# A change to a kernel

A Trainium2 kernel in raw Bass. Each change is traced through the code before it is run; then its result is given, and at the end why.

## The inputs

From the reference program:

~~~python
kernel_name = 'mk_seq_preln_d1_jaxref_r8_515cb0'
~~~

The reference program's inputs, by name, type and shape:

~~~text
L0_attn_x: float32 [8, 512, 256]
L0_attn_Wq: float32 [256, 256]
L0_attn_bq: float32 [256]
L0_attn_Wk: float32 [64, 256]
L0_attn_bk: float32 [64]
L0_attn_Wv: float32 [64, 256]
L0_attn_bv: float32 [64]
L0_attn_Wo: float32 [256, 256]
L0_attn_bo: float32 [256]
L0_ffn_gate_w: float32 [64, 256]
L0_ffn_gu_w: float32 [64, 128, 256]
L0_ffn_dp_w: float32 [64, 256, 64]
L0_ffn_sh_gate_w: float32 [64, 256]
L0_ffn_sh_up_w: float32 [64, 256]
L0_ffn_sh_down_w: float32 [256, 64]
L0_ffn_sh_gate1_w: float32 [1, 256]
~~~

## The kernel

This version passes the check below. Parts that the changes do not touch are left out, as marked.

~~~python
from contextlib import ExitStack
import numpy as np
import concourse.bass as bass
from concourse import mybir
F32 = mybir.dt.float32
F32R = mybir.dt.float32r
BF16 = mybir.dt.bfloat16
I32 = mybir.dt.int32
U32 = mybir.dt.uint32
ALU = mybir.AluOpType
ACT = mybir.ActivationFunctionType
AX = mybir.AxisListType
P = 128
BATCH, SEQ, D = 8, 512, 256
HEADS, KV_HEADS, HEAD_D = 16, 4, 16
KV_D = KV_HEADS * HEAD_D
QK_D = D + KV_D
QKV_D = D + 2 * KV_D
PAIRS_OF_HEADS = HEADS // 2
TILES = SEQ // P
TOKENS = BATCH * SEQ
ALL_TILES = TOKENS // P
KC = D // P
EXPERTS, INNER, TOP = 64, 64, 8
GU = 2 * INNER
SHARED = 2 * INNER + 1
ROUTED = TOKENS * TOP
BLOCKS = ROUTED // P + EXPERTS
ROW = D + 3 * TOP
C_IDX, C_RW, C_DST = D, D + TOP, D + 2 * TOP
EPS = 1e-5
MASKED = -1e30
SKIP = 65536.0
C_IDENT, C_MASK1, C_MASK2, C_TRI, C_PIDX = 0, P, 2 * P, 3 * P, 4 * P
C_COS = 5 * P
C_SIN = C_COS + TILES * 8
C_NSIN = C_SIN + TILES * 8
C_BQKV = C_NSIN + TILES * 8
C_BO = C_BQKV + QKV_D
C_BLK = C_BO + D
C_DSTC = C_BLK + BLOCKS
C_DIGIT = C_DSTC + ALL_TILES * TOP
C_END = C_DIGIT + 4
def held(value):
    return max(value, 0) if isinstance(value, int) else value
def build(nc, x, const, wqkv, wo, wroute, wgu, wdp, wshd, out):
    rows_d = nc.dram_tensor("rows_d", (BLOCKS * P, ROW), F32, kind="Internal").ap()
    res_d = nc.dram_tensor("res_d", (ROUTED, D), F32, kind="Internal").ap()
    x2_d = nc.dram_tensor("x2_d", (TOKENS, D + SHARED), F32, kind="Internal").ap()
    x_v = x.rearrange("b (t p) h -> (b t) p h", p=P)
    x2_v = x2_d.rearrange("(t p) h -> t p h", p=P)
    with ExitStack() as top:
        sem = lambda n: top.enter_context(nc.semaphore(n))
        ksb = lambda n, s, d: top.enter_context(nc.sbuf_tensor(n, s, d))
        cst = ksb("cst", [P, C_END], F32)
        shd_w = ksb("shd_w", [INNER, D], F32)
        taken = ksb("taken", [EXPERTS, BLOCKS], F32)
        ident = cst[:, C_IDENT:C_IDENT + P]
        met_pe, met_dve, met_pool = sem("waits_met_pe"), sem("waits_met_dve"), sem("waits_met_pool")
        with ExitStack() as ctx:
            sb = lambda n, s, d: ctx.enter_context(nc.sbuf_tensor(n, s, d))
            ps = lambda n, s: ctx.enter_context(nc.psum_tensor(n, s, F32))
            two = lambda n, s, d: [sb(f"{n}{k}", s, d) for k in range(2)]
            wqkv_s = sb("wqkv_s", [P, KC, QKV_D], F32)
            wo_s = sb("wo_s", [P, KC, D], F32)
# ... lines 66 to 86 left out
            ks = sb("ks", [P, KV_HEADS, 2, 4, 32], F32R)
# ... lines 88 to 142 left out
            BLANKS = 8
            PIECE = BLOCKS // BLANKS
            def blanks_for(b):
                blocks = (b + 1) * SEQ * TOP // P + EXPERTS - 1
                return min(BLANKS, -(-blocks // PIECE))
            UNIT = 5
            SLOTS = PAIRS_OF_HEADS * UNIT
            PRE_AT, PRE_EVERY, PRE_PARTS = 2, 9, 11
            POST_AT, POST_EVERY, POST_PARTS = 11, 7, 8
            SCATTER_AT = 12
            def beat(steps, h, par, pre=True, main=True, behind=True, late=True):
                nxt = (h, 1) if par == 0 else (h + 1, 0)
                prv = (h, 0) if par == 1 else (h - 1, 1)
                for slot in range(SLOTS):
# ... lines 157 to 173 left out
                    steps["products"](*ago, s)
            def program(eng, steps):
                for name in ("main", "pre", "post", "route", "scatter", "products"):
                    steps.setdefault(name, lambda *a: None)
# ... lines 178 to 189 left out
                beat(steps, half, 0, pre=False, main=False)
                beat(steps, half, 1, pre=False, main=False, behind=False)
            block = ctx.enter_context(nc.Block())
            @block.sync
            def _(sp):
                sp.dma_start(cst[:], const).then_inc(s_const, 16)
                sp.dma_start(wqkv_s[:], wqkv).then_inc(s_const, 16)
                sp.dma_start(wo_s[:], wo).then_inc(s_const, 16)
                sp.dma_start(wroute_s[:], wroute).then_inc(s_const, 16)
                sp.dma_start(shd_w[:], wshd).then_inc(s_const, 16)
                def pre(h, par, t, k):
                    tile = (h * 2 + par) * TILES + t
                    if k == -PRE_AT:
                        sp.wait_ge(s_xn, held(tile - TILES + 1))
                        sp.dma_start(xin[:, t, :], x_v[bass.ds(tile, 1)].rearrange("a p h -> p (a h)")
                                     ).then_inc(s_x[t], 16)
                def post(h, par, t, k):
                    tile = (h * 2 + par) * TILES + t
                    if k == 0:
                        sp.wait_ge(s_xb, held(tile - 1))
                        sp.dma_start(xr[t % 2][:], x_v[bass.ds(tile, 1)].rearrange("a p h -> p (a h)")
                                     ).then_inc(s_xr[t % 2], 16)
                    if k == 7:
                        sp.wait_ge(s_x2, tile + 1)
                        sp.wait_ge(s_pre, tile + 1)
                        sp.dma_start(x2_v[bass.ds(tile, 1)].rearrange("a p h -> p (a h)"), x2[t % 2][:]
                                     ).then_inc(s_x2out[t % 2], 16)
                program(sp, {"pre": pre, "post": post})
                sp.wait_ge(s_x2out[0], 16 * ALL_TILES // 2)
                sp.wait_ge(s_x2out[1], 16 * ALL_TILES // 2)
            @block.gpsimd
            def _(pool):
                pool.memset(blank[:, 0:C_IDX], 0.0)
                pool.memset(blank[:, C_IDX:C_RW], -1.0)
                pool.memset(blank[:, C_RW:ROW], 0.0)
                pool.memset(ones_f[:], 1.0)
                pool.memset(minus_half[:], -0.5)
                pool.memset(col[:], 0.0)
                pool.memset(taken[:], 0.0)
                pool.memset(ks[:].bitcast(F32), 0.0)
                for k in range(2):
                    pool.memset(v1[k][:], 0.0)
                    pool.memset(qs[k][:].bitcast(F32), 0.0)
                    pool.memset(mt[k][:].bitcast(F32), 0.0)
                pool.memset(ones_b[:], 1.0).then_inc(s_memset, 1)
                pool.wait_ge(s_memset, 1)
                for k in range(2):
                    pool.memset(v1[k][:, :, :, 16:17], 1.0)
# ... lines 238 to 240 left out
                last.then_inc(s_memset, 1)
                pool.wait_ge(s_const, 80)
                def pre(h, par, t, k):
                    tile, u = (h * 2 + par) * TILES + t, t % 2
                    if k == 0:
                        pool.wait_ge(s_ln1, tile + 1)
                        pool.sem_inc(met_pool)
                        pool.tensor_scalar(rstd[u][:], mv[u][:, 1:2], EPS, None, ALU.add).then_inc(s_var1, 1)
                        pool.wait_ge(s_var1, tile + 1)
                        pool.tensor_tensor(rstd[u][:], rstd[u][:], minus_half[:], ALU.pow).then_inc(s_rstd1, 1)
                    if k == 4:
                        pool.wait_ge(s_qkv, tile + 1)
                        pool.wait_ge(s_rope, held(tile - 1))
                        heads = qkv[u][:, 0:QK_D].rearrange("p (n a d) -> p n a d", a=2, d=8)
                        sin = lambda c: cst[:, c + 8 * t:c + 8 * t + 8].unsqueeze(1).to_broadcast([P, QK_D // 16, 8])
                        pool.tensor_tensor(rot[u][:, :, 0, :], heads[:, :, 1, :], sin(C_NSIN), ALU.mult)
                        pool.tensor_tensor(rot[u][:, :, 1, :], heads[:, :, 0, :], sin(C_SIN),
                                           ALU.mult).then_inc(s_rot, 1)
                def post(h, par, t, k):
                    tile, u = (h * 2 + par) * TILES + t, t % 2
                    if k == 1:
                        pool.wait_ge(s_xr[u], 16 * ((h * 2 + par) * 2 + t // 2 + 1))
                        pool.wait_ge(s_x2, held(tile - 1))
                        pool.tensor_tensor(xb[u][:], xr[u][:], cst[:, C_BO:C_BO + D], ALU.add).then_inc(s_xb, 1)
                    if k == 3:
                        pool.wait_ge(s_ln2, tile + 1)
                        pool.sem_inc(met_pool)
                        pool.tensor_scalar(rstd2[u][:], mv2[u][:, 1:2], EPS, None, ALU.add).then_inc(s_var2, 1)
                        pool.wait_ge(s_var2, tile + 1)
                        pool.tensor_tensor(rstd2[u][:], rstd2[u][:], minus_half[:], ALU.pow).then_inc(s_rstd2, 1)
                def route(h, par, k):
                    b = h * 2 + par
                    c = lambda k, n=1: col[:, k:k + n]
                    def chained(ins, step):
                        ins.then_inc(s_pool, 1)
                        pool.wait_ge(s_pool, b * STEPS + step)
                        pool.sem_inc(met_pool)
                    STEPS = 12
# ... lines 279 to 295 left out
                    if k == 4:
                        pool.wait_ge(s_erec, b + 1)
                        pool.tensor_tensor(pay[par][:, :, C_RW:C_RW + TOP], etop[:],
                                           erec[:].to_broadcast([P, TILES, TOP]), ALU.mult).then_inc(s_rw, 1)
                    if k == 5:
                        pool.wait_ge(s_base, b + 1)
                        chained(pool.tensor_tensor(c(10), c(8), c(1), ALU.subtract), 6)
                        chained(pool.tensor_tensor(c(14), c(10), c(2), ALU.subtract), 7)
                        pool.tensor_tensor(diag[:], cst[0:EXPERTS, C_IDENT:C_IDENT + EXPERTS].unsqueeze(1)
                                           .to_broadcast([EXPERTS, 3, EXPERTS]),
                                           c(12, 3).unsqueeze(2).to_broadcast([EXPERTS, 3, EXPERTS]),
                                           ALU.mult).then_inc(s_diag, 1)
                        chained(pool.tensor_tensor(c(9), c(8), c(7), ALU.add), 8)
                        chained(pool.tensor_scalar(c(11), c(7), 0.0, c(14), ALU.is_gt, ALU.mult), 9)
# ... lines 310 to 332 left out
            def _(pe):
# ... lines 334 to 336 left out
                def pre(h, par, t, k):
                    tile, u = (h * 2 + par) * TILES + t, t % 2
                    if k == 2:
                        pe.wait_ge(s_xn, tile + 1)
                        pe.wait_ge(s_split, held(4 * tile - 1))
                        for c in range(KC):
                            last = pe.transpose(psp[:, 0, c * P:(c + 1) * P], xn[u][:, c * P:(c + 1) * P], ident)
                        last.then_inc(s_xnT_ps, 1)
                    if k == 3:
                        pe.wait_ge(s_xnT, tile + 1)
                        pe.wait_ge(s_split, held(4 * tile))
                        for c in range(KC):
                            last = pe.matmul(psp[:, 1, 0:QKV_D], xnT[u][:, c, :], wqkv_s[:, c, :],
                                             start=(c == 0), stop=(c == KC - 1))
                        last.then_inc(s_qkv_ps, 1)
                    if k in (7, 8):
                        if k == 7:
                            pe.wait_ge(s_lo, tile + 1)
                            src = qs[u][:]
                        else:
                            src = ks[:].rearrange("p g a c d -> p (g a) c d")
                        for half in range(2):
                            if k == 8:
                                pe.wait_ge(s_split, 4 * tile + half + 1)
                            for n in range(4):
                                last = pe.transpose(psp[:, half, n * P:(n + 1) * P].bitcast(F32R),
                                                    src[:, 4 * half + n].rearrange("p c d -> p (c d)"), ident_r[:])
                            last.then_inc(s_split_ps, 1)
                def scores(h, par, p, bank, at, i, ab):
                    keys = (i + 1) * P
                    pe.matmul(ps1[:, bank, at:at + keys], qT[par][0:96, p, i * P:(i + 1) * P],
                              kT[par][0:96, 2 * (p // 2) + ab, 0:keys], start=True, stop=False)
                    return pe.matmul(ps1[:, bank, at + i * P:at + keys], ident_b[:], mask1[:],
                                     start=False, stop=True)
                def pass1(h, par, p, s):
                    U = (h * 2 + par) * PAIRS_OF_HEADS + p
# ... lines 373 to 392 left out
                def max_up(h, par, p, beside):
                    U = (h * 2 + par) * PAIRS_OF_HEADS + p
                    pe.wait_ge(s_msplit, U + 1)
                    if beside:
                        pe.wait_ge(s_red, 5 * U + 6)
                    for i in range(TILES):
                        last = pe.transpose(ps1[:, 0, i * P:(i + 1) * P].bitcast(F32R), mt[p % 2][:, i, :], ident_r[:])
                    last.then_inc(s_m_ps, 1)
                def scoresT(h, par, p, bank, at, kt, ab):
                    n = SEQ - kt * P
                    pe.matmul(ps2[:, bank, at:at + n], kT[par][:, 2 * (p // 2) + ab, kt * P:(kt + 1) * P],
                              qT[par][:, p, kt * P:SEQ], start=True, stop=False)
                    return pe.matmul(ps2[:, bank, at:at + P], ident_b[:], mask2[:], start=False, stop=True)
                def pass2(h, par, p, s):
                    U = (h * 2 + par) * PAIRS_OF_HEADS + p
# ... lines 408 to 419 left out
                def main(now, one, two, s):
                    if now:
                        pass1(*now, s)
                    if one and s == 1:
                        max_up(*one, now is not None)
                def products(one, two, s):
                    if s < 2 and two:
                        pass2(*two, s + 3)
                    if s >= 2 and one:
                        pass2(*one, s - 2)
                    if s >= 2 and two and two[2] % 2 == 1:
                        for kt in ((0,), (1,), (2, 3))[s - 2]:
                            pv(*two[0:2], two[2] // 2, kt)
# ... lines 433 to 510 left out
            def _(act):
# ... lines 512 to 514 left out
                def pre(h, par, t, k):
                    b = h * 2 + par
                    tile, u = b * TILES + t, t % 2
                    if k == 2:
                        act.wait_ge(s_xnT_ps, tile + 1)
                        act.wait_ge(s_qkv_ps, held(tile - 1))
                        act.copy(xnT[u][:], psp[:, 0, 0:D].rearrange("p (k n) -> p k n", k=KC)).then_inc(s_xnT, 1)
                    if k == 5:
                        act.wait_ge(s_rope, tile + 1)
                        act.wait_ge(s_split_ps, held(4 * tile))
                        flat = rope[u][:].rearrange("p n a d -> p (n a d)")
                        act.copy(qs[u][:, :, 0:2, :], flat[:, 0:D].rearrange("p (n d) -> p n d", d=32).unsqueeze(2)
                                 .to_broadcast([P, PAIRS_OF_HEADS, 2, 32]))
                        kh = flat[:, D:QK_D].rearrange("p (g d) -> p g d", d=HEAD_D)
                        for ab in range(2):
                            dst = ks[:, :, ab, :, 16 * ab:16 * ab + 16]
                            last = act.copy(dst[:, :, 0, :], kh)
                            last = act.copy(dst[:, :, 2, :], kh)
                        last.then_inc(s_hi, 1)
                    if k in (7, 8):
                        if t == 0 and k == 7:
                            act.wait_ge(s_s2, held(40 * (b - 1)))
                        rows = 96 if k == 7 else P
                        for half in range(2):
                            act.wait_ge(s_split_ps, 4 * tile + 2 * (k - 7) + half + 1)
                            act.copy((qT if k == 7 else kT)[par][0:rows, 4 * half:4 * half + 4, t * P:(t + 1) * P],
                                     psp[0:rows, half, :].bitcast(F32R).rearrange("p (n c) -> p n c", n=4)
                                     ).then_inc(s_split, 1)
                    if k == 10:
                        act.wait_ge(s_qkv, tile + 1)
                        act.wait_ge(s_pv, held(KV_HEADS * (b - 1)))
                        act.copy(v1[par][:, t, :, 0:HEAD_D],
                                 qkv[u][:, QK_D:QKV_D].rearrange("p (g d) -> p g d", d=HEAD_D)).then_inc(s_v, 1)
                def exps(h, par, p, s):
                    b = h * 2 + par
                    U = b * PAIRS_OF_HEADS + p
# ... lines 551 to 555 left out
                def main(now, one, two, s):
# ... lines 557 to 561 left out
                    if s == 1 and one:
                        h, par, p = one
                        act.wait_ge(s_m_ps, (h * 2 + par) * PAIRS_OF_HEADS + p + 1)
                        act.copy(qT[par][96:128, p, :], ps1[96:128, 0, :].bitcast(F32R)).then_inc(s_m, 1)
                    if s == 0 and two and two[2] in (2, 4, 6):
                        take_o(*two[0:2], two[2] // 2 - 1)
                def products(one, two, s):
                    if s < 2 and two:
                        exps(*two, s + 3)
                    if s >= 2 and one:
                        exps(*one, s - 2)
                def take_o(h, par, g):
                    b = h * 2 + par
                    act.wait_ge(s_pv, b * KV_HEADS + g + 1)
                    act.wait_ge(s_o_ps, held(TILES * (b - 1)))
                    act.copy(oT[par][:, g, :], psv[:]).then_inc(s_oT, 1)
                def post(h, par, t, k):
                    tile, u = (h * 2 + par) * TILES + t, t % 2
                    if t == 0 and k == -1:
                        take_o(h, par, KV_HEADS - 1)
                    if k == 2:
                        act.wait_ge(s_yT_ps, tile + 1)
                        act.copy(yT[u][:], psq[:, 0:D].rearrange("p (k n) -> p k n", k=KC)).then_inc(s_yT, 1)
                    if k == 5:
                        act.wait_ge(s_x2T_ps, tile + 1)
                        act.copy(x2T[u][:], psq[:, 0:D].rearrange("p (k n) -> p k n", k=KC)).then_inc(s_x2T, 1)
                    if k == 6:
                        act.wait_ge(s_pre_ps, tile + 1)
                        act.copy(logit[par][:, t, :], psq[:, 0:EXPERTS])
                        act.wait_ge(s_x2out[u], held(16 * ((h * 2 + par) * 2 + t // 2)))
                        act.copy(x2[u][:, D:D + SHARED], psq[:, EXPERTS:EXPERTS + SHARED]).then_inc(s_pre, 1)
                def route(h, par, k):
                    b = h * 2 + par
                    if k == 1:
                        act.wait_ge(s_shift, b + 1)
                        act.activation(etop[:], etop[:], ACT.Exp).then_inc(s_etop, 1)
                    if k == 8:
                        act.wait_ge(s_rank_ps, b + 1)
                        act.copy(thd[:], psq[:, 384:512].rearrange("p (a e) -> p a e", a=2)).then_inc(s_thd, 1)
                program(act, {"pre": pre, "main": main, "products": products, "post": post, "route": route})
            @block.vector
            def _(dve):
                dve.wait_ge(s_const, 80)
                dve.tensor_copy(ident_r[:], ident)
                dve.tensor_copy(ident_b[:], ident)
                dve.tensor_copy(mask1[:], cst[:, C_MASK1:C_MASK1 + P])
                dve.tensor_copy(mask2[:], cst[:, C_MASK2:C_MASK2 + P])
                dve.tensor_copy(tri_b[:], cst[:, C_TRI:C_TRI + P]).then_inc(s_conv, 1)
                dve.wait_ge(s_memset, 2)
                def pre(h, par, t, k):
                    tile, u = (h * 2 + par) * TILES + t, t % 2
                    if k == 0:
                        dve.wait_ge(s_x[t], 16 * (h * 2 + par + 1))
                        dve.bn_stats(stat[u][:], xin[:, t, :]).then_inc(s_stat, 1)
                        dve.wait_ge(s_stat, tile + 1)
                        dve.sem_inc(met_dve)
                        dve.bn_aggr(mv[u][:], stat[u][:]).then_inc(s_ln1, 1)
                    if k == 1:
                        dve.wait_ge(s_rstd1, tile + 1)
                        dve.wait_ge(s_ln1, tile + 1)
                        dve.wait_ge(s_xnT_ps, held(tile - 1))
                        dve.tensor_scalar(xn[u][:], xin[:, t, :], mv[u][:, 0:1], rstd[u][:], ALU.subtract,
                                          ALU.mult).then_inc(s_xn, 1)
                    if k == 3:
                        dve.wait_ge(s_qkv_ps, tile + 1)
                        dve.wait_ge(s_rot, held(tile - 1))
                        dve.wait_ge(s_v, held(tile - 1))
                        dve.tensor_tensor(qkv[u][:], psp[:, 1, 0:QKV_D], cst[:, C_BQKV:C_BQKV + QKV_D],
                                          ALU.add).then_inc(s_qkv, 1)
                    if k == 4:
                        dve.wait_ge(s_qkv, tile + 1)
                        dve.wait_ge(s_hi, held(tile - 1))
                        dve.tensor_tensor(rope[u][:], qkv[u][:, 0:QK_D].rearrange("p (n a d) -> p n a d", a=2, d=8),
                                          cst[:, C_COS + 8 * t:C_COS + 8 * t + 8].unsqueeze(1).unsqueeze(1)
                                          .to_broadcast([P, QK_D // 16, 2, 8]), ALU.mult).then_inc(s_cosd, 1)
                    if k == 5:
                        dve.wait_ge(s_cosd, tile + 1)
                        dve.wait_ge(s_rot, tile + 1)
                        dve.tensor_tensor(rope[u][:], rope[u][:], rot[u][:], ALU.add).then_inc(s_rope, 1)
                    if k == 6:
                        dve.wait_ge(s_hi, tile + 1)
                        flat = rope[u][:].rearrange("p n a d -> p (n a d)")
                        dve.tensor_tensor(qs[u][:, :, 2, :], flat[:, 0:D].rearrange("p (n d) -> p n d", d=32),
                                          qs[u][:, :, 0, :], ALU.subtract)
                        kf = flat[:, D:QK_D].rearrange("p (g d) -> p g d", d=HEAD_D)
                        for ab in range(2):
                            c = slice(16 * ab, 16 * ab + 16)
                            last = dve.tensor_tensor(ks[:, :, ab, 1, c], kf, ks[:, :, ab, 0, c], ALU.subtract)
                        last.then_inc(s_lo, 1)
                def main(now, one, two, s):
# ... lines 652 to 654 left out
                    U, u = (h * 2 + par) * PAIRS_OF_HEADS + p, p % 2
                    def largest(tile, bank, at, n, heads):
                        src = ps1[:, bank, at:at + n]
                        if len(heads) == 2:
                            src = src.rearrange("p (a n) -> p a n", a=2)
                        return dve.tensor_reduce(nmax[u][:, tile, heads[0]:heads[-1] + 1], src, AX.X, ALU.max,
                                                 negate=True)
# ... lines 662 to 675 left out
                def post(h, par, t, k):
                    b = h * 2 + par
                    tile, u = b * TILES + t, t % 2
                    if k == 0:
# ... lines 680 to 684 left out
                        dve.tensor_tensor(yb[u][:].rearrange("p (n d) -> p n d", d=HEAD_D), heads[:, :, 0:HEAD_D],
                                          rden[u][:].unsqueeze(2).to_broadcast([P, HEADS, HEAD_D]),
                                          ALU.mult).then_inc(s_y, 1)
                    if k == 3:
                        dve.wait_ge(s_att_ps, tile + 1)
# ... lines 690 to 758 left out
        with ExitStack() as ctx:
            sb = lambda n, s, d: ctx.enter_context(nc.sbuf_tensor(n, s, d))
            ps = lambda n, s: ctx.enter_context(nc.psum_tensor(n, s, F32))
# ... lines 762 to 768 left out
            R = 4
# ... lines 770 to 790 left out
            ROUNDS = BLOCKS // (2 * R)
# ... lines 792 to 807 left out
            def _(sp):
                half = EXPERTS * KC * GU // 2
                sp.dma_start(wgu_s[:, 0:half], wgu[:, 0:half]).then_inc(e_w, 16)
                sp.dma_start(wgu_s[:, half:], wgu[:, half:]).then_inc(e_w, 16)
                sp.dma_start(wdp_s[0:INNER, :], wdp).then_inc(e_w, 16)
                rows_v = rows_d.rearrange("(j p) r -> j p r", p=P)
                def load(n, k):
                    j = n * (2 * R) + k
                    sp.wait_ge(e_a_ps, held(j - 2 * R + 1))
                    sp.wait_ge(e_pick, held(n * 2 - 1 + k // R))
                    sp.wait_ge(e_in, held(j - 2 * R + 1))
                    sp.dma_start(xg[:, k, :], rows_v[bass.ds(j, 1)].rearrange("a p r -> p (a r)")
                                 ).then_inc(e_x[k], 16)
                rounds(sp, (0, load))
            @block.vector
            def _(dve):
                dve.tensor_scalar(pidx_neg[:], cst[0:EXPERTS, C_PIDX:C_PIDX + P], -1.0, None,
                                  ALU.mult).then_inc(e_neg, 1)
                dve.wait_ge(e_own_ps, 1)
                dve.tensor_copy(owner[:], psA[:, 0, 0:BLOCKS]).then_inc(e_own, 1)
                dve.wait_ge(e_own, 1)
                dve.tensor_tensor(digits[:], owner[0:1, :].rearrange("o (w r) -> o w r", r=4),
                                  cst[0:1, C_DIGIT:C_END].unsqueeze(1).to_broadcast([1, BLOCKS // 4, 4]),
                                  ALU.mult).then_inc(e_words, 1)
                dve.wait_ge(e_words, 1)
                dve.tensor_reduce(words_f[:], digits[:], AX.X, ALU.add).then_inc(e_words, 1)
                dve.wait_ge(e_words, 2)
                dve.tensor_copy(words[:], words_f[:]).then_inc(e_words, 1)
                def pick(n, k):
                    if k % R != 0:
                        return
                    j, m = n * (2 * R) + k, k // R
                    q = n * 2 + m
                    for r in range(R):
                        dve.wait_ge(e_x[k + r], 16 * (n + 1))
                    own = owner[:, bass.ds(j, R)].unsqueeze(2).to_broadcast([P, R, TOP])
                    dve.tensor_tensor(hit[:, m], xg[:, k:k + R, C_IDX:C_IDX + TOP], own,
                                      ALU.is_equal).then_inc(e_hit, 1)
                    dve.wait_ge(e_hit, q + 1)
                    dve.tensor_tensor(hits[:, m], xg[:, k:k + R, C_RW:C_RW + 2 * TOP].rearrange(
                        "p r (a k) -> p r a k", a=2), hit[:, m].unsqueeze(2).to_broadcast([P, R, 2, TOP]),
                        ALU.mult).then_inc(e_hits, 1)
                    dve.wait_ge(e_hits, q + 1)
                    dve.tensor_reduce(picked[:, m], hits[:, m], AX.X, ALU.add).then_inc(e_pick, 1)
                def destine(n, k):
                    if k % R != 0:
                        return
                    m = k // R
                    dve.wait_ge(e_pick, n * 2 + m + 1)
                    for r in range(R):
                        dve.wait_ge(e_out[k + r], 16 * n)
                    dve.tensor_scalar(dst_i[:, k:k + R], picked[:, m, :, 1], SKIP, None, ALU.add).then_inc(e_dst, 1)
                def gated(n, k):
                    j = n * (2 * R) + k
                    dve.wait_ge(e_sg, j + 1)
                    dve.wait_ge(e_pick, n * 2 + k // R + 1)
                    dve.wait_ge(e_c_ps, held(j - 1))
                    dve.scalar_tensor_tensor(out=inner[:, k % 2, 0:INNER], in0=sg[:, k % 2, :],
                                             scalar=picked[:, k // R, k % R, 0:1], in1=psB[:, k % 2, INNER:GU],
                                             op0=ALU.mult, op1=ALU.mult).then_inc(e_in, 1)
                def innerT_copy(n, k):
                    j = n * (2 * R) + k
                    dve.wait_ge(e_c_ps, j + 1)
                    dve.wait_ge(e_d_ps, held(j - 1))
                    dve.tensor_copy(innerT[:, k % 2, :], psC[:, k % 2, 0:P]).then_inc(e_c, 1)
                rounds(dve, (2, innerT_copy), (1, gated), (3, destine), (0, pick))
            @block.scalar
            def _(act):
                def xT_copy(n, k):
                    j = n * (2 * R) + k
                    act.wait_ge(e_a_ps, j + 1)
                    act.wait_ge(e_b_ps, held(j - 1))
                    act.copy(xT[:, k % 2], psA[:, k % 2, 0:D].rearrange("p (k n) -> p k n", k=KC)).then_inc(e_a, 1)
                def silu(n, k):
                    j = n * (2 * R) + k
                    act.wait_ge(e_b_ps, j + 1)
                    act.wait_ge(e_in, held(j - 1))
                    act.activation(sg[:, k % 2, :], psB[:, k % 2, 0:INNER], ACT.Silu).then_inc(e_sg, 1)
                def y_copy(n, k):
                    j = n * (2 * R) + k
                    act.wait_ge(e_d_ps, j + 1)
                    act.wait_ge(e_out[k], 16 * n)
                    act.copy(y[:, k, :], psD[:, k % 2, 0:D]).then_inc(e_d, 1)
                rounds(act, (0, xT_copy), (1, silu), (3, y_copy))
            @block.tensor
            def _(pe):
                pe.wait_ge(e_neg, 1)
                pe.matmul(psA[:, 0, 0:BLOCKS], pidx_neg[:], taken[:], start=True, stop=True).then_inc(e_own_ps, 1)
                pe.wait_ge(e_words, 3)
                pe.wait_ge(e_w, 48)
                pe.wait_ge(e_zero, 2)
                offsets = {}
                def load_offsets(n, k):
                    if k == 0:
                        first = -1 if not isinstance(n, int) or n > 0 else 0
                        count = (0 if isinstance(n, int) and n == ROUNDS else 2) - first
                        _, values = nc.values_load_multi_w_load_instructions(
                            words[0:1, bass.ds(n * 2 + first, count)], engines=(mybir.EngineType.PE,),
                            min_val=0, max_val=EXPERTS ** 4 - 1)
                        for w in range(count):
                            for r in range(4):
                                offsets[4 * (first + w) + r] = ((values[w] >> (6 * r)) & (EXPERTS - 1)) * D
                def turn_x(n, k):
                    j = n * (2 * R) + k
                    pe.wait_ge(e_x[k], 16 * (n + 1))
                    pe.wait_ge(e_a, held(j - 1))
                    for c in range(KC):
                        last = pe.transpose(psA[:, k % 2, c * P:(c + 1) * P], xg[:, k, c * P:(c + 1) * P], ident)
                    last.then_inc(e_a_ps, 1)
                def gate_up(n, k):
                    j = n * (2 * R) + k
                    off = offsets[k - 2 * R if k >= 2 * R - 1 else k]
                    pe.wait_ge(e_a, j + 1)
                    pe.wait_ge(e_in, held(j - 1))
                    for c in range(KC):
                        last = pe.matmul(psB[:, k % 2, 0:GU], xT[:, k % 2, c, :], wgu_s[:, bass.ds(off + c * GU, GU)],
                                         start=(c == 0), stop=(c == KC - 1))
                    last.then_inc(e_b_ps, 1)
                def turn_inner(n, k):
                    j = n * (2 * R) + k
                    pe.wait_ge(e_in, j + 1)
                    pe.wait_ge(e_c, held(j - 1))
                    pe.transpose(psC[:, k % 2, 0:P], inner[:, k % 2, :], ident).then_inc(e_c_ps, 1)
                def down(n, k):
                    j = n * (2 * R) + k
                    off = offsets[k - 2 * R if k >= 2 * R - 3 else k]
                    pe.wait_ge(e_c, j + 1)
                    pe.wait_ge(e_d, held(j - 1))
                    pe.matmul(psD[:, k % 2, 0:D], innerT[:, k % 2, :], wdp_s[:, bass.ds(off, D)],
                              start=True, stop=True).then_inc(e_d_ps, 1)
                rounds(pe, (0, load_offsets), (0, turn_x), (1, gate_up), (2, turn_inner), (3, down))
            @block.gpsimd
            def _(pool):
                pool.memset(inner[:], 0.0).then_inc(e_zero, 1)
                pool.wait_ge(e_zero, 1)
                pool.memset(wdp_s[INNER:P, :], 0.0).then_inc(e_zero, 1)
                def scatter(n, k):
                    j = n * (2 * R) + k
                    pool.wait_ge(e_dst, n * 2 + k // R + 1)
                    pool.wait_ge(e_d, j + 1)
                    pool.sem_inc(met_pool)
                    pool.indirect_dma_start(
                        res_d, bass.IndirectOffsetOnAxis(ap=dst_i[:, k:k + 1], axis=0), y[:, k, :], None,
                        bounds_check=ROUTED - 1, oob_is_err=False).then_inc(e_out[k], 16)
                rounds(pool, (0, scatter))
                for k in range(2 * R):
                    pool.wait_ge(e_out[k], 16 * ROUNDS)
        with ExitStack() as ctx:
            sb = lambda n, s, d: ctx.enter_context(nc.sbuf_tensor(n, s, d))
            ps = lambda n, s: ctx.enter_context(nc.psum_tensor(n, s, F32))
            R = 4
            yk = sb("yk", [P, R, TOP, D], F32)
            xs = sb("xs", [P, R, D + SHARED], F32)
            gate = sb("gate", [P, 2, INNER], F32)
            sgate = sb("sgate", [P, 2, 1], F32)
            sh = sb("sh", [P, 2, INNER], F32)
            shT = sb("shT", [INNER, 2, P], F32)
            acc = sb("acc", [P, 2, D], F32)
            acc2 = sb("acc2", [P, 2, D], F32)
            fin = sb("fin", [P, 2, D], F32)
            psS = ps("psS", [P, 2, SEQ])
            psY = ps("psY", [P, 2, SEQ])
            (c_gate, c_sh, c_t_ps, c_t, c_y_ps, c_acc, c_acc2, c_fin) = [sem(n) for n in (
                "gate_ready sh_ready shT_psum shT_ready shdown_psum sum_ready sum2_ready fin_ready").split()]
            c_in = [sem(f"yk_in{k}") for k in range(R)]
            c_out = [sem(f"fin_out{k}") for k in range(2)]
            block = ctx.enter_context(nc.Block())
            def tiles(eng, step):
                step(0)
                with eng.Fori(1, ALL_TILES // R) as n:
                    step(n)
            @block.sync
            def _(sp):
                res_v = res_d.rearrange("(t p k) h -> t p k h", p=P, k=TOP)
                def step(n):
                    for k in range(R):
                        j = n * R + k
                        sp.wait_ge(c_acc, held(j - R + 1))
                        sp.wait_ge(c_acc2, held(j - R + 1))
                        sp.dma_start(yk[:, k], res_v[bass.ds(j, 1)].rearrange("a p k h -> p (a k) h")
                                     ).then_inc(c_in[k], 16)
                        sp.dma_start(xs[:, k], x2_v[bass.ds(j, 1)].rearrange("a p h -> p (a h)")
                                     ).then_inc(c_in[k], 16)
                tiles(sp, step)
            @block.scalar
            def _(act):
                out_v = out.rearrange("b (t p) h -> (b t) p h", p=P)
                def step(n):
                    for k in range(R):
                        j = n * R + k
                        act.wait_ge(c_in[k], 32 * (n + 1))
                        act.wait_ge(c_sh, held(j - 1))
                        act.activation(gate[:, k % 2, :], xs[:, k, D:D + INNER], ACT.Silu)
                        act.activation(sgate[:, k % 2, :], xs[:, k, D + 2 * INNER:D + SHARED],
                                       ACT.Sigmoid).then_inc(c_gate, 1)
                        act.wait_ge(c_t_ps, j + 1)
                        act.wait_ge(c_y_ps, held(j - 1))
                        act.copy(shT[:, k % 2, :], psS[0:INNER, k % 2, 0:P]).then_inc(c_t, 1)
                        act.wait_ge(c_fin, j + 1)
                        act.dma_start(out_v[bass.ds(j, 1)].rearrange("a p h -> p (a h)"), fin[:, k % 2, :]
                                      ).then_inc(c_out[k % 2], 16)
                tiles(act, step)
                for k in range(2):
                    act.wait_ge(c_out[k], 16 * ALL_TILES // 2)
            @block.tensor
            def _(pe):
                def step(n):
                    for k in range(R):
                        j = n * R + k
                        pe.wait_ge(c_sh, j + 1)
                        pe.wait_ge(c_t, held(j - 1))
                        pe.sem_inc(met_pe)
                        pe.transpose(psS[0:INNER, k % 2, 0:P], sh[:, k % 2, :], ident).then_inc(c_t_ps, 1)
                        pe.wait_ge(c_t, j + 1)
                        pe.wait_ge(c_fin, held(j - 1))
                        pe.matmul(psY[:, k % 2, 0:D], shT[:, k % 2, :], shd_w[:], start=True,
                                  stop=True).then_inc(c_y_ps, 1)
                tiles(pe, step)
            @block.vector
            def _(dve):
                def step(n):
                    for k in range(R):
                        j = n * R + k
                        dve.wait_ge(c_gate, j + 1)
                        dve.wait_ge(c_t_ps, held(j - 1))
                        dve.scalar_tensor_tensor(out=sh[:, k % 2, :], in0=gate[:, k % 2, :],
                                                 scalar=sgate[:, k % 2, :], in1=xs[:, k, D + INNER:D + 2 * INNER],
                                                 op0=ALU.mult, op1=ALU.mult).then_inc(c_sh, 1)
                        dve.wait_ge(c_in[k], 32 * (n + 1))
                        dve.tensor_reduce(acc[:, k % 2, :], yk[:, k].rearrange("p k h -> p h k"), AX.X,
                                          ALU.add).then_inc(c_acc, 1)
                        dve.wait_ge(c_acc, j + 1)
                        dve.tensor_tensor(acc2[:, k % 2, :], acc[:, k % 2, :], xs[:, k, 0:D], ALU.add
                                          ).then_inc(c_acc2, 1)
                        dve.wait_ge(c_acc2, j + 1)
                        dve.wait_ge(c_y_ps, j + 1)
                        dve.wait_ge(c_out[k % 2], held(16 * (n * 2 + k // 2)))
                        dve.tensor_tensor(fin[:, k % 2, :], psY[:, k % 2, 0:D], acc2[:, k % 2, :],
                                          ALU.add).then_inc(c_fin, 1)
                tiles(dve, step)
def constants():
    c = np.zeros((P, C_END), np.float32)
    p = np.arange(P)
    c[:, C_IDENT:C_IDENT + P] = np.eye(P)
    c[:, C_MASK1:C_MASK1 + P] = np.where(p[None, :] > p[:, None], MASKED, 0.0)
    c[:, C_MASK2:C_MASK2 + P] = np.where(p[:, None] > p[None, :], MASKED, 0.0)
    c[:, C_TRI:C_TRI + P] = p[:, None] < p[None, :]
    c[:, C_PIDX:C_PIDX + P] = p[:, None]
    i = np.arange(1, HEAD_D // 2 + 1, dtype=np.float32)
    thetas = np.float32(10000.0) ** (np.float32(-2.0) * (i - np.float32(1.0)) / np.float32(HEAD_D))
    ang = np.arange(1, SEQ + 1, dtype=np.float32)[:, None] * thetas.astype(np.float32)
    for at, table in ((C_COS, np.cos(ang)), (C_SIN, np.sin(ang)), (C_NSIN, -np.sin(ang))):
        c[:, at:at + TILES * 8] = table.astype(np.float32).reshape(TILES, P, 8).transpose(1, 0, 2).reshape(P, -1)
    c[:, C_BLK:C_BLK + BLOCKS] = P * np.arange(BLOCKS)
    token = np.arange(ALL_TILES)[None, :, None] * P + p[:, None, None]
    c[:, C_DIGIT:C_END] = float(EXPERTS) ** np.arange(4)
    c[:, C_DSTC:C_DIGIT] = (token * TOP + np.arange(TOP) - SKIP).reshape(P, -1)
    return c
def kernel(**inputs):
    import concourse.bacc as _bacc
    from concourse.bass_utils import run_bass_kernel_spmd as _run
    a = {k.replace("L0_", ""): np.asarray(v) for k, v in inputs.items()}
    def rows(w):
        return np.ascontiguousarray(w.T.reshape(KC, P, -1).transpose(1, 0, 2))
    const = constants()
    const[:, C_BQKV:C_BQKV + QKV_D] = np.concatenate([a["attn_bq"], a["attn_bk"], a["attn_bv"]])[None, :]
    const[:, C_BO:C_BO + D] = a["attn_bo"][None, :]
    arrays = {
        "x_in": a["attn_x"],
        "const_in_d": const,
        "wqkv_in": rows(np.concatenate([a["attn_Wq"], a["attn_Wk"], a["attn_Wv"]])),
        "wo_in": rows(a["attn_Wo"]),
        "wroute_in": rows(np.concatenate([a["ffn_gate_w"], a["ffn_sh_gate_w"], a["ffn_sh_up_w"],
                                          a["ffn_sh_gate1_w"]])),
        "wgu_in": np.ascontiguousarray(
            a["ffn_gu_w"].reshape(EXPERTS, GU, KC, P).transpose(3, 0, 2, 1).reshape(P, -1)),
        "wdp_in": np.ascontiguousarray(a["ffn_dp_w"].transpose(2, 0, 1).reshape(INNER, -1)),
        "wshd_in": np.ascontiguousarray(a["ffn_sh_down_w"].T),
    }
    nc = _bacc.Bacc("TRN2", target_bir_lowering=False, num_devices=1)
    args = []
    for name, v in arrays.items():
        arrays[name] = np.ascontiguousarray(v)
        args.append(nc.dram_tensor(name, v.shape, mybir.dt.from_np(v.dtype), kind="ExternalInput").ap())
    args.append(nc.dram_tensor("out_d", (BATCH, SEQ, D), F32, kind="ExternalOutput").ap())
# ... lines 1093 to 1096 left out
~~~

## The check

Each version is built for the chip and then run in the instruction-level simulator with its race detector on. The run must end, and the outputs must be finite and agree with the reference within bounds. A version can fail by a data race, a semaphore race, a deadlock, NaN or inf, wrong values, a read of memory that it has not written, or a refusal by the build. The simulator fills memory that was never written with NaN and refuses most reads of bytes that still belong to an earlier tile.

## Change 1, to the kernel above

~~~diff
--- before.py
+++ after.py
@@ -53,7 +53,7 @@
         sem = lambda n: top.enter_context(nc.semaphore(n))
         ksb = lambda n, s, d: top.enter_context(nc.sbuf_tensor(n, s, d))
         cst = ksb("cst", [P, C_END], F32)
-        shd_w = ksb("shd_w", [INNER, D], F32)
+        shd_w = ksb("shd_w", [P, D], F32)
         taken = ksb("taken", [EXPERTS, BLOCKS], F32)
         ident = cst[:, C_IDENT:C_IDENT + P]
         met_pe, met_dve, met_pool = sem("waits_met_pe"), sem("waits_met_dve"), sem("waits_met_pool")
@@ -196,7 +196,7 @@
                 sp.dma_start(wqkv_s[:], wqkv).then_inc(s_const, 16)
                 sp.dma_start(wo_s[:], wo).then_inc(s_const, 16)
                 sp.dma_start(wroute_s[:], wroute).then_inc(s_const, 16)
-                sp.dma_start(shd_w[:], wshd).then_inc(s_const, 16)
+                sp.dma_start(shd_w[0:INNER, :], wshd).then_inc(s_const, 16)
                 def pre(h, par, t, k):
                     tile = (h * 2 + par) * TILES + t
                     if k == -PRE_AT:
@@ -602,6 +602,7 @@
             @block.vector
             def _(dve):
                 dve.wait_ge(s_const, 80)
+                dve.memset(shd_w[INNER:P, :], 0.0)
                 dve.tensor_copy(ident_r[:], ident)
                 dve.tensor_copy(ident_b[:], ident)
                 dve.tensor_copy(mask1[:], cst[:, C_MASK1:C_MASK1 + P])
@@ -958,93 +959,114 @@
             R = 4
             yk = sb("yk", [P, R, TOP, D], F32)
             xs = sb("xs", [P, R, D + SHARED], F32)
-            gate = sb("gate", [P, 2, INNER], F32)
-            sgate = sb("sgate", [P, 2, 1], F32)
-            sh = sb("sh", [P, 2, INNER], F32)
-            shT = sb("shT", [INNER, 2, P], F32)
+            sig = sb("sig", [P, 2, INNER + 1], F32)
+            prod = sb("prod", [P, 2, INNER], F32)
+            sh = sb("sh", [P, 2, P], F32)
+            shT = sb("shT", [P, 2, P], F32)
             acc = sb("acc", [P, 2, D], F32)
-            acc2 = sb("acc2", [P, 2, D], F32)
             fin = sb("fin", [P, 2, D], F32)
             psS = ps("psS", [P, 2, SEQ])
             psY = ps("psY", [P, 2, SEQ])
-            (c_gate, c_sh, c_t_ps, c_t, c_y_ps, c_acc, c_acc2, c_fin) = [sem(n) for n in (
-                "gate_ready sh_ready shT_psum shT_ready shdown_psum sum_ready sum2_ready fin_ready").split()]
+            ON_PE = 2
+            (c_zero, c_sig, c_prod, c_sh, c_t_ps, c_t, c_y_ps, c_acc, c_fin) = [sem(n) for n in (
+                "zero_padding sigmoid_ready product_ready sh_ready shT_psum shT_ready added_psum sum_ready "
+                "fin_ready").split()]
             c_in = [sem(f"yk_in{k}") for k in range(R)]
             c_out = [sem(f"fin_out{k}") for k in range(2)]
             block = ctx.enter_context(nc.Block())
-            def tiles(eng, step):
-                step(0)
+            def tiles(eng, *stages):
+                def some(n, ks):
+                    for k in ks:
+                        for behind, stage in stages:
+                            if not isinstance(n, int) or 0 <= n * R + k - behind < ALL_TILES:
+                                stage(n - 1 if k < behind else n, (k - behind) % R)
+                some(0, range(R))
                 with eng.Fori(1, ALL_TILES // R) as n:
-                    step(n)
+                    some(n, range(R))
+                some(ALL_TILES // R, range(max(behind for behind, _ in stages)))
             @block.sync
             def _(sp):
                 res_v = res_d.rearrange("(t p k) h -> t p k h", p=P, k=TOP)
-                def step(n):
-                    for k in range(R):
-                        j = n * R + k
-                        sp.wait_ge(c_acc, held(j - R + 1))
-                        sp.wait_ge(c_acc2, held(j - R + 1))
-                        sp.dma_start(yk[:, k], res_v[bass.ds(j, 1)].rearrange("a p k h -> p (a k) h")
-                                     ).then_inc(c_in[k], 16)
-                        sp.dma_start(xs[:, k], x2_v[bass.ds(j, 1)].rearrange("a p h -> p (a h)")
-                                     ).then_inc(c_in[k], 16)
-                tiles(sp, step)
+                def load(n, k):
+                    j = n * R + k
+                    sp.wait_ge(c_acc, held(j - R + 1))
+                    sp.wait_ge(c_y_ps, held(j - R + 1))
+                    sp.dma_start(yk[:, k], res_v[bass.ds(j, 1)].rearrange("a p k h -> p (a k) h")
+                                 ).then_inc(c_in[k], 16)
+                    sp.dma_start(xs[:, k], x2_v[bass.ds(j, 1)].rearrange("a p h -> p (a h)")
+                                 ).then_inc(c_in[k], 16)
+                tiles(sp, (0, load))
+            @block.gpsimd
+            def _(pool):
+                pool.memset(sh[:], 0.0).then_inc(c_zero, 1)
+                pool.wait_ge(c_zero, 1)
+                pool.memset(shT[:], 0.0).then_inc(c_zero, 1)
             @block.scalar
             def _(act):
                 out_v = out.rearrange("b (t p) h -> (b t) p h", p=P)
-                def step(n):
-                    for k in range(R):
-                        j = n * R + k
-                        act.wait_ge(c_in[k], 32 * (n + 1))
-                        act.wait_ge(c_sh, held(j - 1))
-                        act.activation(gate[:, k % 2, :], xs[:, k, D:D + INNER], ACT.Silu)
-                        act.activation(sgate[:, k % 2, :], xs[:, k, D + 2 * INNER:D + SHARED],
-                                       ACT.Sigmoid).then_inc(c_gate, 1)
-                        act.wait_ge(c_t_ps, j + 1)
-                        act.wait_ge(c_y_ps, held(j - 1))
-                        act.copy(shT[:, k % 2, :], psS[0:INNER, k % 2, 0:P]).then_inc(c_t, 1)
-                        act.wait_ge(c_fin, j + 1)
-                        act.dma_start(out_v[bass.ds(j, 1)].rearrange("a p h -> p (a h)"), fin[:, k % 2, :]
-                                      ).then_inc(c_out[k % 2], 16)
-                tiles(act, step)
+                def sigmoid(n, k):
+                    j = n * R + k
+                    act.wait_ge(c_in[k], 32 * (n + 1))
+                    act.wait_ge(c_sh, held(j - 1))
+                    act.activation(sig[:, k % 2, :], xs[:, k, D:D + INNER + 1], ACT.Sigmoid).then_inc(c_sig, 1)
+                def shT_copy(n, k):
+                    j = n * R + k
+                    act.wait_ge(c_t_ps, j + 1)
+                    act.wait_ge(c_y_ps, held(j - 1))
+                    act.copy(shT[:, k % 2, :], psS[:, k % 2, 0:P]).then_inc(c_t, 1)
+                def store(n, k):
+                    j = n * R + k
+                    act.wait_ge(c_fin, j + 1)
+                    act.dma_start(out_v[bass.ds(j, 1)].rearrange("a p h -> p (a h)"), fin[:, k % 2, :]
+                                  ).then_inc(c_out[k % 2], 16)
+                tiles(act, (0, sigmoid), (1, shT_copy), (3, store))
                 for k in range(2):
                     act.wait_ge(c_out[k], 16 * ALL_TILES // 2)
             @block.tensor
             def _(pe):
-                def step(n):
-                    for k in range(R):
-                        j = n * R + k
-                        pe.wait_ge(c_sh, j + 1)
-                        pe.wait_ge(c_t, held(j - 1))
-                        pe.sem_inc(met_pe)
-                        pe.transpose(psS[0:INNER, k % 2, 0:P], sh[:, k % 2, :], ident).then_inc(c_t_ps, 1)
-                        pe.wait_ge(c_t, j + 1)
-                        pe.wait_ge(c_fin, held(j - 1))
-                        pe.matmul(psY[:, k % 2, 0:D], shT[:, k % 2, :], shd_w[:], start=True,
-                                  stop=True).then_inc(c_y_ps, 1)
-                tiles(pe, step)
+                pe.wait_ge(c_zero, 2)
+                def turn(n, k):
+                    j = n * R + k
+                    pe.wait_ge(c_sh, j + 1)
+                    pe.wait_ge(c_t, held(j - 1))
+                    pe.transpose(psS[:, k % 2, 0:P], sh[:, k % 2, :], ident).then_inc(c_t_ps, 1)
+                def add(n, k):
+                    j = n * R + k
+                    pe.wait_ge(c_in[k], 32 * (n + 1))
+                    pe.wait_ge(c_fin, held(j - 1))
+                    at = psY[:, k % 2, 0:D]
+                    pe.matmul(at, ident, xs[:, k, 0:D], start=True, stop=False)
+                    for c in range(ON_PE):
+                        pe.matmul(at, ident, yk[:, k, c, :], start=False, stop=False)
+                    pe.wait_ge(c_t, j + 1)
+                    pe.matmul(at, shT[:, k % 2, :], shd_w[:], start=False, stop=True).then_inc(c_y_ps, 1)
+                tiles(pe, (1, turn), (2, add))
             @block.vector
             def _(dve):
-                def step(n):
-                    for k in range(R):
-                        j = n * R + k
-                        dve.wait_ge(c_gate, j + 1)
-                        dve.wait_ge(c_t_ps, held(j - 1))
-                        dve.scalar_tensor_tensor(out=sh[:, k % 2, :], in0=gate[:, k % 2, :],
-                                                 scalar=sgate[:, k % 2, :], in1=xs[:, k, D + INNER:D + 2 * INNER],
-                                                 op0=ALU.mult, op1=ALU.mult).then_inc(c_sh, 1)
-                        dve.wait_ge(c_in[k], 32 * (n + 1))
-                        dve.tensor_reduce(acc[:, k % 2, :], yk[:, k].rearrange("p k h -> p h k"), AX.X,
-                                          ALU.add).then_inc(c_acc, 1)
-                        dve.wait_ge(c_acc, j + 1)
-                        dve.tensor_tensor(acc2[:, k % 2, :], acc[:, k % 2, :], xs[:, k, 0:D], ALU.add
-                                          ).then_inc(c_acc2, 1)
-                        dve.wait_ge(c_acc2, j + 1)
-                        dve.wait_ge(c_y_ps, j + 1)
-                        dve.wait_ge(c_out[k % 2], held(16 * (n * 2 + k // 2)))
-                        dve.tensor_tensor(fin[:, k % 2, :], psY[:, k % 2, 0:D], acc2[:, k % 2, :],
-                                          ALU.add).then_inc(c_fin, 1)
-                tiles(dve, step)
+                dve.wait_ge(c_zero, 2)
+                def gated(n, k):
+                    j = n * R + k
+                    dve.wait_ge(c_in[k], 32 * (n + 1))
+                    dve.tensor_tensor(prod[:, k % 2, :], xs[:, k, D:D + INNER], xs[:, k, D + INNER + 1:D + SHARED],
+                                      ALU.mult).then_inc(c_prod, 1)
+                    dve.wait_ge(c_prod, j + 1)
+                    dve.wait_ge(c_sig, j + 1)
+                    dve.wait_ge(c_t_ps, held(j - 1))
+                    dve.scalar_tensor_tensor(out=sh[:, k % 2, 0:INNER], in0=sig[:, k % 2, 0:INNER],
+                                             scalar=sig[:, k % 2, INNER:INNER + 1], in1=prod[:, k % 2, :],
+                                             op0=ALU.mult, op1=ALU.mult).then_inc(c_sh, 1)
+                def total(n, k):
+                    dve.wait_ge(c_in[k], 32 * (n + 1))
+                    dve.tensor_reduce(acc[:, k % 2, :], yk[:, k, ON_PE:TOP].rearrange("p k h -> p h k"), AX.X,
+                                      ALU.add).then_inc(c_acc, 1)
+                def finish(n, k):
+                    j = n * R + k
+                    dve.wait_ge(c_acc, j + 1)
+                    dve.wait_ge(c_y_ps, j + 1)
+                    dve.wait_ge(c_out[k % 2], held(16 * (n * 2 + k // 2)))
+                    dve.tensor_tensor(fin[:, k % 2, :], psY[:, k % 2, 0:D], acc[:, k % 2, :], ALU.add
+                                      ).then_inc(c_fin, 1)
+                tiles(dve, (0, gated), (2, finish), (1, total))
 def constants():
     c = np.zeros((P, C_END), np.float32)
     p = np.arange(P)
@@ -1077,8 +1099,8 @@
         "const_in_d": const,
         "wqkv_in": rows(np.concatenate([a["attn_Wq"], a["attn_Wk"], a["attn_Wv"]])),
         "wo_in": rows(a["attn_Wo"]),
-        "wroute_in": rows(np.concatenate([a["ffn_gate_w"], a["ffn_sh_gate_w"], a["ffn_sh_up_w"],
-                                          a["ffn_sh_gate1_w"]])),
+        "wroute_in": rows(np.concatenate([a["ffn_gate_w"], a["ffn_sh_gate_w"], a["ffn_sh_gate1_w"],
+                                          a["ffn_sh_up_w"]])),
         "wgu_in": np.ascontiguousarray(
             a["ffn_gu_w"].reshape(EXPERTS, GU, KC, P).transpose(3, 0, 2, 1).reshape(P, -1)),
         "wdp_in": np.ascontiguousarray(a["ffn_dp_w"].transpose(2, 0, 1).reshape(INNER, -1)),
~~~

### Trace

**1. The diff, hunk by hunk.**
- `shd_w` grows from `[INNER, D]` to `[P, D]`.
- The weight DMA now targets `shd_w[0:INNER, :]`.
- Vector gains `dve.memset(shd_w[INNER:P, :], 0.0)`.
- The third section has new buffers `sig`, `prod`, `sh` `[P,2,P]` and `shT` `[P,2,P]`. `gate`, `sgate` and `acc2` are gone.
- New semaphores are `c_zero`, `c_sig` and `c_prod`. `c_gate` and `c_acc2` are gone.
- `tiles` becomes a skewed pipeline of stages.
- A gpsimd body is added with two memsets.
- PE sums `xs`, two of the eight `yk` slices and the shared product in `psY`.
- Vector reduces six slices and adds `psY`.
- `wroute_in` swaps the order of `gate1` and `up`.

**2. Padding rows of `shd_w`.** The new matmul contracts over 128 rows with `shd_w[:]`. Rows 0-63 come from `wshd` (64 x 256), counted in `s_const` 80. Rows 64-127 come from the memset, at a partition start of 64. The two writes are disjoint. The memset carries no increment, but later Vector work does: `tri_b` with `s_conv`. The Vector queue is FIFO, and the exits of two blocks lie between the memset and the matmul. The buffer is in `top`, so no other tensor takes its bytes. Each tensor is reserved on all partitions, so the bytes per partition stay at 1024.

**3. Column order.** The shared columns of `x2` are now gate (D..D+63), gate1 (D+64) and up (D+65..D+128); `SHARED` = 129. `sig` covers D..D+64, 65 columns, matching `INNER + 1`. `prod` multiplies D..D+63 by D+65..D+128, 64 columns each. `sh` = sigmoid(gate) · sigmoid(gate1) · gate · up, which equals the old silu(gate) · sigmoid(gate1) · up. The printed consumer before this section, `act.copy(x2[u][:, D:D + SHARED], psq[...])`, moves all 129 columns unchanged. Experts still occupy the first 64.

**4. `tiles` by hand.** `ALL_TILES` = 32 and R = 4.
- Head, n=0: slot 0 gives gated(0); slot 1 gives gated(1), total(0); slot 2 gives gated(2), finish(0), total(1).
- Loop, n=1, k=0: behind 2 gives stage(0, 2), j=2; behind 3 gives stage(0, 1), j=1. No wait value is negative there.
- Tail, n=8: Vector has k=0,1. k=0 gives finish (7,2)=30 and total 31; k=1 gives finish 31, while total would be 32 and is rejected. PE: k=0 gives turn 31, add 30; k=1 gives add 31. ACT: copy 31, then stores 29, 30, 31 over three slots.

Every stage runs for tiles 0 to 31 exactly once. SP has no tail.

**5. Could the skew deadlock?** In slot s:
- ACT sigmoid(s) needs the load and gated(s-2). copy(s-1) needs turn(s-1) and add(s-3). store(s-3) needs finish(s-3).
- PE turn(s-1) needs gated(s-1) and copy(s-3). add(s-2) needs finish(s-4) and copy(s-2).
- Vector gated(s) needs sigmoid(s) and turn(s-2). finish(s-2) needs total(s-2), add(s-2) and the store of s-4.
- SP load(s) needs total(s-4) and add(s-4).

Within one slot the links are load(s) to sigmoid(s) and gated(s), sigmoid(s) to gated(s), turn(s-1) to copy(s-1), and add(s-2) to finish(s-2). copy(s-2) and gated(s-1) belong to slot s-1, and store(s-4) likewise. All links therefore go to an earlier slot or forward within one, so no cycle forms.

**6. Input slots and `c_in`.** Two DMAs share `c_in[k]`, and every reader waits for 32·(n+1), the full count of both. Can the next load's increments arrive before some reader's wait? load(j+4) waits `c_acc` >= j+1 and `c_y_ps` >= j+1. The first covers total(j). The second covers add(j), which waited `c_t` j+1, hence turn(j), hence `c_sh` j+1, hence gated(j) with its `c_sig` wait on sigmoid(j). All four waiters and all reads of `xs` and `yk` are behind it. `xs` needs no separate `c_acc2` any more, because the residual read is in `add`.

**7. Other shared buffers.**
- `sig`: sigmoid(j) waits `c_sh` >= j-1, so gated(j-2) has read it.
- `sh`: gated(j) waits `c_t_ps` >= j-1, turn(j-2).
- `shT`: copy(j) waits `c_y_ps` >= j-1, add(j-2).
- `fin`: `c_out[k % 2]` >= 16·(2n + k//2). For j=5 (n=1, k=1) this is 32, the two earlier odd stores 1 and 3.

For `acc` and `prod` the overwriter shares Vector with the reader. total(s-1) overwrites what finish(s-3) read a slot earlier; no semaphore chain covers it, since add(s-2) proves only finish(s-4). Is program order enough? The Trainium skill's PSUM page gives strict FIFO, and its Vector page says the drain keeps a next op from starting until the pipe empties, though one that is not held starts earlier. Its warning concerns reading a fresh result, not overwriting a consumed input. gated(s) and finish(s-2) also stand between. The next write of `prod` comes after gated's `c_prod` wait for the tile between, whose product Vector computes after the read. Fresh reads are waited: `c_prod` j+1 before `sh`, `c_acc` j+1 before `fin`.

**8. Zero padding.** Pool fills `sh`, waits `c_zero` 1, fills `shT` and raises it to 2. Each value can only be met one way. Vector waits 2 before the first write to `sh`, which keeps columns 64-127 zero. PE waits 2 before the first transpose. ACT does not wait on it, yet its write to `shT` follows `c_t_ps` from a PE that did. `act.copy(shT[:, k % 2, :], psS[:, k % 2, 0:P])` fills all 128 rows, the upper 64 with zeros.

**9. PSUM.** `psS` and `psY` each have one 2 KiB bank per parity. turn(j) waits `c_t` >= j-1, so copy(j-2) has left its bank. add(j) waits `c_fin` >= j-1, so finish(j-2) has left its bank. In one `psY` bank the chain is `start=True` on 256 columns, two middles, then `stop=True` after `c_t` j+1. The PSUM page's rule that only the group's first matmul clears written bits is kept: no second group opens in that bank, as the interleaved transposes go to `psS`. Vector's final add takes one PSUM and one SBUF input, which that page permits.

**10. Values in the sum.** The identity matmul gives xs + yk[0] + yk[1], and the reduce covers 2..7, so all eight slices are counted once. Identity products would spread a NaN across partitions. The earlier full reduce already read every `yk` row and the `acc2` add read `xs[:, k, 0:D]`, so those rows carried finite data; the scatter and the `x2` store that write them are unchanged.

**11. Removed lines.** `pe.sem_inc(met_pe)` goes from before the transpose. No printed line waits on `met_pe`, and the two data waits remain. Lines 334 to 510 of PE are partly left out, so any use there cannot be settled.

**12. Weighing.** No fault was found on the printed lines. The riskiest new access is the PE reading `xs` and `yk` two slots late; `sp.wait_ge(c_y_ps, held(j - R + 1))` closes it. Next is the `acc` overwrite, closed by Vector's FIFO. The forecast is a pass.

Verdict before the run: it passes the check (chance of passing: 88 in 100).

### Result

The version passed the check.

## Why change 1 passed

A near version failed with a data race:

~~~text
RaceCondition: Serialization hazard (Pool instruction with Q7 core 4 writing SBUF partitions 64-79 then Pool instruction with Q7 core 0 writing SBUF partitions 64-79): the earlier instruction is Pool instruction #9 and engine Pool is only synchronized with Pool instructions through #4 when the current instruction issues; two Q7 cores both reading, or both writing, the same 16 SBUF partitions at the same time can corrupt data and hang the Pool engine (seen on trn2 hardware). Make the Pool engine wait for the earlier instruction's completion before it issues the current one.
Earlier instruction:
[cut]
~~~

From that version to this one:

~~~diff
--- before.py
+++ after.py
@@ -226,5 +226,4 @@
                 pool.memset(minus_half[:], -0.5)
                 pool.memset(col[:], 0.0)
-                pool.memset(shd_w[INNER:P, :], 0.0)
                 pool.memset(taken[:], 0.0)
                 pool.memset(ks[:].bitcast(F32), 0.0)
@@ -604,4 +603,5 @@
             def _(dve):
                 dve.wait_ge(s_const, 80)
+                dve.memset(shd_w[INNER:P, :], 0.0)
                 dve.tensor_copy(ident_r[:], ident)
                 dve.tensor_copy(ident_b[:], ident)
~~~

The easiest place to break was not the pipeline but the zero padding of `shd_w`. The new matmul `pe.matmul(at, shT[:, k % 2, :], shd_w[:], start=False, stop=True)` reads all 128 rows, so rows 64 to 127 need a writer. The line that keeps this right is `dve.memset(shd_w[INNER:P, :], 0.0)` on the Vector engine.

The near version had the same fill on Pool, between `pool.memset(col[:], 0.0)` and `pool.memset(taken[:], 0.0)`, with no wait around it. The rule comes from the message: two Q7 cores both writing the same 16 partitions need a completion wait between the Pool instructions. Cores are counted from the operand's start partition, so a fill that starts at partition 64 has core 0 on partitions 64-79. A full-height fill starting at 0 has core 4 there. The message names exactly that pair, core 4 then core 0. Pool instruction #9 is not identified in the printed text; the later one is the `shd_w` fill: it starts at partition 64, and its removal is the only change on Pool.

On Vector there are no Q7 cores. The two fills of the third section, `sh` and `shT`, both start at partition 0 and have a `c_zero` wait between them.

The trace in hindsight. The forecast was right, and step 2 reached the decisive line, but it looked only at the bytes, the buffer's lifetime, FIFO order and the start at 64. It did not name the risk that the engine choice removes: the same fill on Pool is the near version's race. Step 8 noted the wait on `c_zero` without tying it to Q7 cores.

Step 7 is false in "no semaphore chain covers it". Before total(s-1), finish(s-2) waits `c_acc` for total(s-2), and gated(s) waits `c_prod` for its own product; Vector runs both of those producers after finish(s-3). Step 12's "closed by Vector's FIFO" therefore names only part of the order. The pass settles for the simulator the `acc` and `prod` overwrites; the chip is not run. Step 11 rested on left-out lines for `met_pe`.

To carry over. When a change adds a Pool fill whose start partition differs from that of neighbouring Pool instructions, map the Q7 cores from each operand's start and look for a completion wait between them, or check that the fill sits on another engine.
